# A change to a kernel

A Trainium2 kernel in raw Bass. Each change is traced through the code before it is run; then its result is given, and at the end why.

## The inputs

The reference program's inputs, by name, type and shape:

~~~text
L0_attn_a_x: float32 [2, 512, 256]
L0_attn_a_block_values: float32 [128, 64, 64, 16]
L0_attn_a_cols: int32 [128]
L0_attn_a_rows: int32 [128]
L0_attn_b_Wq: float32 [2048, 256]
L0_attn_b_Wk: float32 [512, 256]
L0_attn_b_Wv: float32 [512, 256]
L0_attn_b_Wo: float32 [256, 2048]
L0_attn_b_q_scale: float32 [128]
L0_attn_b_k_scale: float32 [128]
L0_ffn_gate_w: float32 [16, 256]
L0_ffn_w13: float32 [16, 352, 256]
L0_ffn_w2: float32 [16, 256, 176]
L0_ffn_sw13: float32 [704, 256]
L0_ffn_sw2: float32 [256, 352]
~~~

## The kernel

This version passes the check below. Parts that the changes do not touch are left out, as marked.

~~~python
from contextlib import ExitStack
import concourse.bass as bass
from concourse import mybir
F32 = mybir.dt.float32
F32R = mybir.dt.float32r
BF16 = mybir.dt.bfloat16
I32 = mybir.dt.int32
ALU = mybir.AluOpType
ACT = mybir.ActivationFunctionType
AX_X = mybir.AxisListType.X
P = 128
B, C, D = 2, 512, 256
NT = B * C // P
GC = C // P
KH = D // P
NBLK, BS, KS = 128, 64, 16
NCB = C // BS
NST = KS // 2
HO = BS // 2
XPITCH = 272
NE, EI, TOPK = 16, 176, 6
NRT = NE * EI // P
SI = 2 * EI
SHARED = (SI - 2 * P, P, P)
NSH = len(SHARED)
NTILE = NSH + NRT
HALF = B * C // 2
HT = NT // 2
NH, NKV, HD = 16, 4, 128
REP = NH // NKV
NU = B * REP
NQ = C // P
POFF = [P * (j * (j + 1) // 2) for j in range(NQ + 1)]
TOFF = [P * sum(NQ - i for i in range(k)) for k in range(NQ + 1)]
FIRST_W2 = KH * 2 * SHARED[0]
LN_EPS = 1e-5
QK_EPS = 1e-6
MASKED = -1e30
def keep_busy(t, pm, bank, count):
    for _ in range(count):
        t.matmul(bank[:], pm["zeros"][:, 0:P], pm["zeros"][:], start=True, stop=True)
def layernorm_factors(tag, cm, pm):
    stats, moments, var_eps, rstd, X = (pm[n] for n in ("stats", "moments", "var_eps", "rstd", "X"))
    s = {n: cm(f"{tag}_{n}") for n in ("stats_done", "moments_done", "var_ready", "rstd_ready")}
    def statistics(v, tiles):
        for t in tiles:
            v.bn_stats(stats[:, t, :], X[:, t, :]).then_inc(s["stats_done"], 1)
    def variances(v, half, count):
        part = slice(half * HT, half * HT + HT)
        v.wait_ge(s["stats_done"], count)
        for t in range(half * HT, half * HT + HT):
            v.bn_aggr(moments[:, t, :], stats[:, t, :]).then_inc(s["moments_done"], 1)
        v.wait_ge(s["moments_done"], half * HT + HT)
        v.tensor_scalar(var_eps[:, part], moments[:, part, 1], LN_EPS, None, ALU.add).then_inc(s["var_ready"], 1)
    def powers(g, half):
        part = slice(half * HT, half * HT + HT)
# ... lines 57 to 59 left out
    return dict(statistics=statistics, variances=variances, powers=powers, rstd_ready=s["rstd_ready"])
def layernorm_engines(tag, factors, early, busy, ctx, nc, cm, pm, ps):
    sb = lambda n, s, d: ctx.enter_context(nc.sbuf_tensor(f"{tag}_{n}", s, d))
# ... lines 63 to 66 left out
    X = pm["X"]
    def vector(v, between=None):
        def normalize(half):
            v.wait_ge(factors["rstd_ready"], half + 1)
            for t in range(half * HT, half * HT + HT):
                v.tensor_scalar(xn[:, t, :], X[:, t, :], moments[:, t, 0:1], rstd[:, t:t + 1],
                                ALU.subtract, ALU.mult).then_inc(s["xn_ready"], 1)
        def low_half(half):
            for kh in range(KH):
# ... lines 76 to 78 left out
                v.tensor_tensor(xt_lo[:, kh, dst], ps[4 + b][:], xt_hi[:, kh, dst].bitcast(F32),
                                ALU.subtract).then_inc(s["xt_lo_done"], 1)
        normalize(0)
        if not early:
# ... lines 83 to 104 left out
            a.activation(xt_hi[:, kh, half * HALF:half * HALF + HALF], ps[4 + b][:], ACT.Copy)\
             .then_inc(s["xt_hi_done"], 1)
    return xt_hi, xt_lo, s["xt_hi_done"], s["xt_lo_done"], dict(vector=vector, tensor=tensor, scalar=scalar)
def conv_phase(nc, cm, pm, ps, ins, wconv, following, prefetch):
    with ExitStack() as ctx:
        sb = lambda n, s, d: ctx.enter_context(nc.sbuf_tensor(f"cv_{n}", s, d))
        x_dup = sb("x_dup", [P, B, NCB, D], F32)
        xc_hi, xc_lo = sb("xc_hi", [P, NCB, B, XPITCH], F32R), sb("xc_lo", [P, NCB, B, XPITCH], F32R)
        raw = [sb(f"raw{i}", [P, HO * P], F32) for i in range(4)]
        ws_hi = [sb(f"ws_hi{i}", [P, NCB * NCB, BS], F32R) for i in range(2)]
        ws_lo = [sb(f"ws_lo{i}", [P, NCB * NCB, BS], F32R) for i in range(2)]
        colrow = sb("colrow", [P, 2], I32)
        colrow_f = sb("colrow_f", [P, 2], F32)
        pair = sb("pair", [P, 1], F32)
        high = sb("high", [P, 1], F32)
        pair_iota, pair_iota_f = sb("pair_iota", [P, NCB * NCB], I32), sb("pair_iota_f", [P, NCB * NCB], F32)
        onehot = sb("onehot", [P, NCB * NCB], F32)
        ones = pm["ones"]
        zeros = pm["zeros"]
        any_high = sb("any_high", [1, 1], I32)
        stats, moments = sb("stats", [P, B * NCB, 6], F32), sb("moments", [P, B * NCB, 2], F32)
        var_eps, rstd = sb("var_eps", [P, B * NCB], F32), sb("rstd", [P, B * NCB], F32)
        s = {n: cm(f"cv_{n}") for n in (
            "x_in", "zeros_ready", "ones_ready", "xd_in", "cr_in", "iota_done", "const_done", "cr_conv", "pair_part", "pair_ready", "onehot_ready",
            "count_ready", "flag_ready", "stats_done", "moments_done", "var_ready", "rstd_ready", "xn_ready",
            "pads_ready", "xc_hi_done", "xc_lo_done", "summed", "ws_hi_done", "ws_lo_done", "ws_free", "conv_done",
            "x_added")}
        raw_in = [cm(f"cv_raw_in{i}") for i in range(4)]
        PARTS = (4, 2, 2, 2)
        first_in = [[cm(f"cv_first_in{i}_{q}") for q in range(n)] for i, n in enumerate(PARTS)]
        X = pm["X"]
        block = ctx.enter_context(nc.Block())
        WARM = 32
        BANKS = 4
        LAST_ORDER = (2, 3, 0, 1)
        OB = HO // BANKS
        @block.sync
        def _(sp):
            sp.dma_start(colrow[:, 0:1], ins["cols"].rearrange("(n a) -> n a", a=1)).then_inc(s["cr_in"], 16)
            sp.dma_start(colrow[:, 1:2], ins["rows"].rearrange("(n a) -> n a", a=1)).then_inc(s["cr_in"], 16)
            for b in range(B):
                for k in range(2):
                    sp.dma_start(x_dup[k * BS:(k + 1) * BS, b, :, :],
                                 ins["x"][b].rearrange("(c i) t -> i c t", i=BS)).then_inc(s["xd_in"], 16)
            for h in range(4):
                n = HO * P // PARTS[h]
                for q in range(PARTS[h]):
                    part = slice(q * n, (q + 1) * n)
                    sp.dma_start(raw[h][:, part], wconv[h][:, part]).then_inc(first_in[h][q], 16)
            with sp.Fori(1, NST // 2) as i:
                for h in range(4):
                    sp.wait_ge(s["summed"], i * 4 * BANKS + (h - 4 + 1) * BANKS)
                    sp.dma_start(raw[h][:], wconv[bass.ds(i * 4 + h, 1)].rearrange("a n f -> (a n) f"))\
                      .then_inc(raw_in[h], 16)
            sp.dma_start(X[:], ins["x"].rearrange("b (g p) t -> p (b g) t", p=P)).then_inc(s["x_in"], 16)
            prefetch[0](sp)
        @block.scalar
        def _(a):
            def round_input(b, k):
                a.wait_ge(s["pads_ready"], 2)
                a.wait_ge(s["xn_ready"], NCB * (b + 1))
                lo = KS - 1 - k
                a.activation(xc_hi[k * BS:(k + 1) * BS, :, b, lo:lo + D], x_dup[k * BS:(k + 1) * BS, b, :, :],
                             ACT.Copy).then_inc(s["xc_hi_done"], 1)
            def round_stage(st, slot, banks=range(2 * BANKS)):
                if 0 in banks:
                    a.wait_ge(s["ws_free"], st + 1)
                for q in banks:
                    a.wait_ge(s["summed"], st * 2 * BANKS + q + 1)
                    h, bk = divmod(q, BANKS)
                    o0 = h * HO + bk * OB
                    a.activation(ws_hi[slot][:, :, o0:o0 + OB].rearrange("p c o -> p o c"),
                                 ps[bk][:].rearrange("p (o c) -> p o c", o=OB), ACT.Copy)\
                     .then_inc(s["ws_hi_done"], 1)
            round_stage(0, 0, range(0, 4))
            round_input(0, 0)
            round_stage(0, 0, range(4, 5))
            round_input(0, 1)
            round_stage(0, 0, range(5, 7))
            round_input(1, 0)
            round_stage(0, 0, range(7, 8))
            round_stage(1, 1, range(0, 1))
            round_input(1, 1)
            round_stage(1, 1, range(1, 8))
            with a.Fori(1, NST // 2) as i:
                for u in range(2):
                    round_stage(i * 2 + u, u)
        def split_input(engine, b, k):
            lo = KS - 1 - k
            engine.wait_ge(s["xc_hi_done"], 2 * b + k + 1)
            engine.tensor_tensor(xc_lo[k * BS:(k + 1) * BS, :, b, lo:lo + D], x_dup[k * BS:(k + 1) * BS, b, :, :],
                                 xc_hi[k * BS:(k + 1) * BS, :, b, lo:lo + D].bitcast(F32),
                                 ALU.subtract).then_inc(s["xc_lo_done"], 1)
        @block.gpsimd
        def _(g):
            g.iota(pair_iota[:], pattern=[[1, NCB * NCB]], base=0, channel_multiplier=0).then_inc(s["iota_done"], 1)
            g.memset(pm["minus_half"][:], -0.5).then_inc(s["const_done"], 1)
            g.memset(pm["ident"][:], 0.0).then_inc(s["const_done"], 1)
            g.memset(pm["ident_b"][:], 0.0).then_inc(s["const_done"], 1)
            g.memset(pm["causal"][:], 0.0).then_inc(s["const_done"], 1)
            for x in (xc_hi, xc_lo):
                g.memset(x[:, :, :, 0:KS - 1].bitcast(F32), 0.0).then_inc(s["pads_ready"], 1)
            g.wait_ge(s["const_done"], 4)
            for m in (pm["ident"], pm["ident_b"]):
                g.affine_select(out=m[:], in_=m[:], compare_op=ALU.not_equal, fill=1.0, base=0,
                                pattern=[[-1, P]], channel_multiplier=1)
            g.affine_select(out=pm["causal"][:], in_=pm["causal"][:], compare_op=ALU.is_ge, fill=MASKED, base=0,
                            pattern=[[-1, P]], channel_multiplier=1)
            for b in range(B):
                part = slice(b * NCB, (b + 1) * NCB)
                g.wait_ge(s["var_ready"], b + 1)
                g.tensor_tensor(rstd[:, part], var_eps[:, part], pm["minus_half"][:, part], ALU.pow)\
                 .then_inc(s["rstd_ready"], 1)
            g.wait_ge(s["rstd_ready"], B)
            for b in range(B):
                split_input(g, b, 1)
            g.wait_ge(s["xc_lo_done"], 2 * B)
            following["powers"](g, 0)
        @block.vector
        def _(v):
            v.memset(zeros[:], 0.0).then_inc(s["zeros_ready"], 1)
            v.memset(ones[:], 1.0).then_inc(s["ones_ready"], 1)
            v.wait_ge(s["cr_in"], 32)
            v.tensor_copy(colrow_f[:], colrow[:]).then_inc(s["cr_conv"], 1)
            v.wait_ge(s["iota_done"], 1)
            v.tensor_copy(pair_iota_f[:], pair_iota[:]).then_inc(s["cr_conv"], 1)
            v.wait_ge(s["cr_conv"], 2)
            v.scalar_tensor_tensor(out=pair[:], in0=colrow_f[:, 0:1], scalar=float(NCB), in1=colrow_f[:, 1:2],
                                   op0=ALU.mult, op1=ALU.add).then_inc(s["pair_part"], 1)
            v.tensor_tensor(high[:], colrow_f[:, 0:1], colrow_f[:, 1:2], ALU.max).then_inc(s["pair_part"], 1)
            v.wait_ge(s["pair_part"], 2)
            v.tensor_scalar(onehot[:], pair_iota_f[:], pair[:, 0:1], None, ALU.is_equal).then_inc(s["onehot_ready"], 1)
            v.tensor_scalar(high[:], high[:], float(NCB // 2), None, ALU.is_ge).then_inc(s["pair_ready"], 1)
            v.wait_ge(s["count_ready"], 1)
            v.tensor_scalar(any_high[:], ps[0][0:1, 0:1], 0.5, None, ALU.is_ge).then_inc(s["flag_ready"], 1)
            def low_stage(st, slot, banks=range(2 * BANKS)):
                for q in banks:
                    v.wait_ge(s["ws_hi_done"], st * 2 * BANKS + q + 1)
                    h, bk = divmod(q, BANKS)
                    o0 = h * HO + bk * OB
                    v.tensor_tensor(ws_lo[slot][:, :, o0:o0 + OB].rearrange("p c o -> p o c"),
                                    ps[bk][:].rearrange("p (o c) -> p o c", o=OB),
                                    ws_hi[slot][:, :, o0:o0 + OB].bitcast(F32).rearrange("p c o -> p o c"),
                                    ALU.subtract).then_inc(s["ws_lo_done"], 1)
            v.wait_ge(s["xd_in"], 64)
            for b in range(B):
                tiles = range(b * NCB, (b + 1) * NCB)
                for n in tiles:
                    v.bn_stats(stats[:, n, :], x_dup[:, b, n % NCB, :]).then_inc(s["stats_done"], 1)
                for n in tiles:
                    v.wait_ge(s["stats_done"], n + 1)
                    v.bn_aggr(moments[:, n, :], stats[:, n, :]).then_inc(s["moments_done"], 1)
                v.wait_ge(s["moments_done"], (b + 1) * NCB)
                part = slice(b * NCB, (b + 1) * NCB)
                v.tensor_scalar(var_eps[:, part], moments[:, part, 1], LN_EPS, None, ALU.add)\
                 .then_inc(s["var_ready"], 1)
            low_stage(0, 0, range(3))
            for b in range(B):
                v.wait_ge(s["rstd_ready"], b + 1)
                for c in range(NCB):
                    n = b * NCB + c
                    v.tensor_scalar(x_dup[:, b, c, :], x_dup[:, b, c, :], moments[:, n, 0:1], rstd[:, n:n + 1],
                                    ALU.subtract, ALU.mult).then_inc(s["xn_ready"], 1)
                low_stage(0, 0, range(3 + b, 4 + b))
            low_stage(0, 0, range(5, 6))
            split_input(v, 0, 0)
            low_stage(0, 0, range(6, 8))
            split_input(v, 1, 0)
            low_stage(1, 1)
            with v.Fori(1, NST // 2) as i:
                for u in range(2):
                    low_stage(i * 2 + u, u)
            v.wait_ge(s["x_in"], 16)
            for n, r in enumerate(LAST_ORDER):
                v.wait_ge(s["conv_done"], n + 1)
                dst = X[:].rearrange("p (b g) t -> p g b t", b=B)[:, r]
                v.tensor_tensor(dst, dst, ps[4 + r][:].rearrange("p (b t) -> p b t", b=B), ALU.add)\
# ... lines 282 to 287 left out
        def _(t):
            t.wait_ge(s["zeros_ready"], 1)
            def open_accumulators(steps):
                for n in steps:
                    t.matmul(ps[4 + n % GC][:], zeros[:, 0:P], zeros[:], start=n < GC, stop=False)
            open_accumulators(range(2 * GC))
            t.wait_ge(s["pair_ready"], 1)
            t.wait_ge(s["ones_ready"], 1)
            t.matmul(ps[0][0:1, 0:1], high[:, 0:1], ones[:, 0:1], start=True, stop=True).then_inc(s["count_ready"], 1)
            open_accumulators(range(2 * GC, WARM))
            t.sem_inc(s["ws_free"], 2)
            def sum_blocks(st, slot, use, first):
                for h in range(2):
                    if use is not None:
                        t.wait_ge(raw_in[2 * slot + h], 16 * use)
                    for bk in range(BANKS):
                        if use is None:
                            t.wait_ge(first_in[2 * slot + h][bk * PARTS[2 * slot + h] // BANKS], 16)
                        if not (first and h == 0):
                            t.wait_ge(s["ws_lo_done"], st * 2 * BANKS + (h - 1) * BANKS + bk + 1)
                        for o in range(OB):
                            w0 = (bk * OB + o) * P
                            m = t.matmul(ps[bk][:, o * NCB * NCB:(o + 1) * NCB * NCB],
                                         raw[2 * slot + h][:, w0:w0 + P], onehot[:], start=True, stop=True)
                        m.then_inc(s["summed"], 1)
            def products(slot, c, r, tap):
                w = c * NCB + 2 * r
                hi, lo = (x[:, c, :, bass.ds(tap, D)] for x in (xc_hi, xc_lo))
                w_hi, w_lo = (x[slot][:, w:w + 2, :].rearrange("p c o -> p (c o)") for x in (ws_hi, ws_lo))
                for lhs, rhs in ((w_hi, hi), (w_lo, hi), (w_hi, lo)):
                    t.matmul(ps[4 + r][:], lhs, rhs, start=False, stop=False)
            def convolve(st, slot, last=False):
                t.wait_ge(s["ws_lo_done"], (st + 1) * 2 * BANKS)
                with t.If(flag != 0):
                    for c in range(NCB):
                        for r in range(GC):
                            if c >= NCB // 2 or r >= GC // 2:
                                products(slot, c, r, st * 2)
                if not last:
                    for c in range(NCB // 2):
                        for r in range(GC // 2):
                            products(slot, c, r, st * 2)
                else:
                    for r in LAST_ORDER:
                        if r < GC // 2:
                            for c in range(NCB // 2):
                                products(slot, c, r, st * 2)
                        t.matmul(ps[4 + r][:], zeros[:, 0:P], zeros[:], start=False,
                                 stop=True).then_inc(s["conv_done"], 1)
            t.wait_ge(s["onehot_ready"], 1)
            t.wait_ge(s["flag_ready"], 1)
            sum_blocks(0, 0, None, True)
            sum_blocks(1, 1, None, False)
            flag = t.value_load(any_high[0:1, 0:1], min_val=0, max_val=1)
            t.wait_ge(s["xc_lo_done"], 2 * B)
            with t.Fori(0, NST // 2 - 1) as i:
                for u in range(2):
                    convolve(i * 2 + u, u)
                    t.sem_inc(s["ws_free"], 1)
                    sum_blocks(i * 2 + u + 2, u, i + 1, False)
            for u in range(2):
                convolve(NST - 2 + u, u, last=u == 1)
            keep_busy(t, pm, ps[1], 8)
def ffn_phase(nc, cm, pm, ps, ins, tag, factors, early, prefetched, following, prefetch, out):
    with ExitStack() as ctx:
        sb = lambda n, s, d: ctx.enter_context(nc.sbuf_tensor(f"{tag}_{n}", s, d))
        xt_hi, xt_lo, xt_hi_done, xt_done, ln = layernorm_engines(tag, factors, early, (8, 4), ctx, nc, cm, pm, ps)
        WC = KH * 2 * P
# ... lines 356 to 367 left out
        NEP = NE + 2
# ... lines 369 to 377 left out
        LOGITS_T, LOGITS, TOKEN_WEIGHTS = 0, 2, 3
        LOGITS_COPIED, EXPONENTS = 0, 3
        SHIFTED = 2
        w_in = [cm(f"{tag}_w_in{i}") for i in range(2)]
        X = pm["X"]
        pg, pu, py = ps[0:4:2], ps[1:4:2], ps[4:8]
        block = ctx.enter_context(nc.Block())
        @block.sync
        def _(sp):
            def load(m, slot, w13, w2, rows):
                sp.dma_start(wraw[slot][:, 0:KH * 2 * rows], w13).then_inc(w_in[slot], 16)
                sp.dma_start(wraw[slot][0:rows, WC:WC + D], w2).then_inc(w_in[slot], 16)
            r0 = SHARED[0]
            for m in range(1, NSH):
                rows = SHARED[m]
                load(m, m % 2, ins[f"sw13_{m}"], ins["sw2"][r0:r0 + rows, :], rows)
                r0 += rows
            if prefetch is not None:
                sp.wait_ge(s["w2_lo_done"], 1)
                prefetch[0](sp)
            with sp.Fori(0, NRT // 2) as i:
                for u in range(2):
                    sp.wait_ge(s["w2_lo_done"], i * 2 + (NSH + u - 1))
                    load(None, (NSH + u) % 2, ins["w13"][bass.ds(i * 2 + u, 1)].rearrange("a p f -> (a p) f"),
                         ins["w2"][bass.ds(i * 2 + u, 1)].rearrange("a p f -> (a p) f"), P)
            if out is not None:
                for q in range(4):
                    sp.wait_ge(s["x_added"], q + 1)
                    b, g0 = divmod(2 * q, GC)
                    sp.dma_start(out[b].rearrange("(g p) t -> p g t", p=P)[:, g0:g0 + 2, :],
                                 X[:, 2 * q:2 * q + 2, :]).then_inc(s["out_done"], 16)
                sp.wait_ge(s["out_done"], 64)
# ... lines 410 to 413 left out
        def columns(part):
            return (slice(0, HALF), 0) if part is None else (slice(part * HALF // 2, (part + 1) * HALF // 2), part)
# ... lines 416 to 537 left out
            def spread(x, n=NE):
                return x[:].unsqueeze(2).to_broadcast([P, NT, n])
# ... lines 540 to 715 left out
def attention_phase(nc, cm, pm, ps, ins, factors, prefetched, following, prefetch):
    with ExitStack() as ctx:
        sb = lambda n, s, d: ctx.enter_context(nc.sbuf_tensor(f"at_{n}", s, d))
        xt_hi, xt_lo, _, xt_done, ln = layernorm_engines("at", factors, False, (8, 9), ctx, nc, cm, pm, ps)
        GW = (REP + 2) * HD
# ... lines 721 to 746 left out
        X = pm["X"]
# ... lines 748 to 750 left out
        S_BANK = ((0, 0), (0, P), (1, 0), (2, 0))
        QSUM_COL = 3 * P
        Q_BANK, T_BANK, O_BANK = 3, 4, 7
        Y_BANKS = {False: (4, 5, 6, 7), True: (3, 0, 6, 7)}
        KV_BANK = (3, 0, 1, 2)
        T_CUTS = (0, TOFF[1], TOFF[2], TOFF[4])
        block = ctx.enter_context(nc.Block())
        def steps_of(k):
            return (k if k < NU else None, k - 1 if 1 <= k <= NU else None, k - 2 if 2 <= k <= NU else None,
                    k + 1 if k + 1 < NU else None)
        @block.sync
        def _(sp):
            sp.dma_start(raw_q, ins["wqkv"][0].rearrange("p (k f) -> p k f", k=KH)[:, :, 0:REP * HD])\
              .then_inc(s["w_in"], 16)
            sp.dma_start(scales[:, 0:1], ins["q_scale"].rearrange("(d a) -> d a", a=1)).then_inc(s["scale_in"], 16)
            sp.dma_start(scales[:, 1:2], ins["k_scale"].rearrange("(d a) -> d a", a=1)).then_inc(s["scale_in"], 16)
            sp.dma_start(oraw[:], ins["wo"][0]).then_inc(s["o_in"], 16)
            sp.wait_ge(s["wkv_lo_done"], 1)
            prefetch[0](sp)
            with sp.Fori(1, NKV) as g:
                sp.wait_ge(s["wq_lo_done"], g)
                sp.dma_start(wraw[:], ins["wqkv"][bass.ds(g, 1)].rearrange("a p f -> (a p) f")).then_inc(s["w_in"], 16)
                sp.wait_ge(s["wo_lo_done"], g)
                sp.dma_start(oraw[:], ins["wo"][bass.ds(g, 1)].rearrange("a p f -> (a p) f")).then_inc(s["o_in"], 16)
# ... lines 775 to 869 left out
        def _(p):
            def low_kv_weights(g):
                p.wait_ge(s["wkv_hi_done"], g + 1)
                p.tensor_tensor(wkv_lo[:], first_kv if isinstance(g, int) else raw_kv, wkv_hi[:].bitcast(F32), ALU.subtract).then_inc(s["wkv_lo_done"], 1)
            def low_q_weights(g):
                p.wait_ge(s["wq_hi_done"], g + 1)
                p.tensor_tensor(wq_lo[:], raw_q, wq_hi[:].bitcast(F32), ALU.subtract).then_inc(s["wq_lo_done"], 1)
            low_kv_weights(0)
            factors["powers"](p, 1)
            low_q_weights(0)
            def key_factors(g):
                for b in range(B):
                    part = slice(b * NQ, (b + 1) * NQ)
                    p.wait_ge(s["ksum_eps_done"], g * B + (b + 1))
                    p.tensor_tensor(krs[:, part], ksum_eps[:, part], pm["minus_half"][:, part], ALU.pow)\
                     .then_inc(s["krs_done"], 1)
            def query_factor(g, u):
                p.wait_ge(s["qsum_done"], g * NU + (u + 1))
                p.tensor_tensor(qrs[:, u % 2, :], qsum[:, u % 2, :], pm["minus_half"][:, 0:NQ], ALU.pow)\
                 .then_inc(s["qrs_done"], 1)
            def group(g, last):
                for u in range(1, NU):
                    query_factor(g, u)
                    if u == 2:
                        p.wait_ge(s["wo_hi_done"], g + 1)
                        p.tensor_tensor(wo_lo[:].rearrange("p h d -> p (h d)"), oraw[:],
                                        wo_hi[:].rearrange("p h d -> p (h d)").bitcast(F32), ALU.subtract)\
                         .then_inc(s["wo_lo_done"], 1)
                    if u == 4 and not last:
                        low_kv_weights(g + 1)
                if not last:
                    low_q_weights(g + 1)
                    key_factors(g + 1)
                    query_factor(g + 1, 0)
            key_factors(0)
            query_factor(0, 0)
            with p.Fori(0, NKV - 1) as g:
                group(g, False)
            group(NKV - 1, True)
            following["powers"](p, 0)
# ... lines 910 to 1223 left out
def build(nc, ins, out):
    with ExitStack() as ctx:
        cm = lambda n: ctx.enter_context(nc.semaphore(n))
        sb = lambda n, s, d: ctx.enter_context(nc.sbuf_tensor(n, s, d))
        ps = [ctx.enter_context(nc.psum_tensor(f"bank{i}", [P, 512], F32)) for i in range(8)]
        pm = {
            "X": sb("X", [P, NT, D], F32),
            "ident": sb("ident", [P, P], F32),
            "ident_b": sb("ident_b", [P, P], BF16),
            "causal": sb("causal", [P, P], BF16),
            "zeros": sb("zeros", [P, B * D], BF16),
# ... lines 1235 to 1243 left out
        factors = [layernorm_factors(tag, cm, pm) for tag in ("f1", "at", "f2")]
        first_in = cm("first_in")
        def first_ffn(sp, with_gate):
            if with_gate:
                sp.dma_start(pm["gate_w"][:], ins["gate_w"]).then_inc(first_in, 16)
            rows = SHARED[0]
            sp.dma_start(pm["first_w"][:, 0:KH * 2 * rows], ins["sw13_0"]).then_inc(first_in, 16)
            sp.dma_start(pm["first_w"][0:rows, FIRST_W2:FIRST_W2 + D], ins["sw2"][0:rows, :]).then_inc(first_in, 16)
        def first_attention(sp):
            sp.dma_start(pm["first_w"][:, 0:KH * 2 * HD].rearrange("p (k f) -> p k f", k=KH),
                         ins["wqkv"][0].rearrange("p (k f) -> p k f", k=KH)[:, :, REP * HD:(REP + 2) * HD])\
              .then_inc(first_in, 16)
        prefetch = [(lambda sp: first_ffn(sp, True), lambda e: e.wait_ge(first_in, 48)),
                    (first_attention, lambda e: e.wait_ge(first_in, 64)),
                    (lambda sp: first_ffn(sp, False), lambda e: e.wait_ge(first_in, 96))]
        conv_phase(nc, cm, pm, ps, ins, ins["wconv"], factors[0], prefetch[0])
        ffn_phase(nc, cm, pm, ps, ins, "f1", factors[0], True, prefetch[0], factors[1], prefetch[1], None)
        attention_phase(nc, cm, pm, ps, ins, factors[1], prefetch[1], factors[2], prefetch[2])
        ffn_phase(nc, cm, pm, ps, ins, "f2", factors[2], False, prefetch[2], None, None, out)
def kernel(**inputs):
# ... lines 1264 to 1269 left out
    layouts = {
        "x": a["attn_a_x"],
        "cols": a["attn_a_cols"],
        "rows": a["attn_a_rows"],
        "wconv": a["attn_a_block_values"].reshape(NBLK, 2, HO, BS, NST, 2).transpose(4, 1, 0, 2, 5, 3)
                 .reshape(2 * NST, NBLK, HO * P),
        "gate_w": a["ffn_gate_w"].reshape(NE, KH, P).transpose(2, 1, 0).reshape(P, KH * NE),
        "w13": routed13.transpose(1, 2, 0, 3, 4).reshape(2, NRT, P, KH, P).transpose(1, 4, 3, 0, 2)
               .reshape(NRT, P, KH * 2 * P),
# ... lines 1279 to 1288 left out
    for m, rows in enumerate(SHARED):
# ... lines 1290 to 1292 left out
    arrays, ins = {}, {}
    for name, value in layouts.items():
        value = np.ascontiguousarray(value)
        arrays[f"in_{name}"] = value
        ins[name] = nc.dram_tensor(f"in_{name}", value.shape, mybir.dt.from_np(value.dtype), kind="ExternalInput").ap()
    out = nc.dram_tensor("out", (B, C, D), F32, kind="ExternalOutput").ap()
# ... lines 1299 to 1301 left out
~~~

## The check

Each version is built for the chip and then run in the instruction-level simulator with its race detector on. The run must end, and the outputs must be finite and agree with the reference within bounds. A version can fail by a data race, a semaphore race, a deadlock, NaN or inf, wrong values, a read of memory that it has not written, or a refusal by the build. The simulator fills memory that was never written with NaN and refuses most reads of bytes that still belong to an earlier tile.

## Change 1, to the kernel above

~~~diff
--- before.py
+++ after.py
@@ -16,8 +16,9 @@
 NBLK, BS, KS = 128, 64, 16
 NCB = C // BS
 NST = KS // 2
-HO = BS // 2
 XPITCH = 272
+NPE, ND = 5, 3
+CO, OB, DB = 16, 8, 8
 NE, EI, TOPK = 16, 176, 6
 NRT = NE * EI // P
 SI = 2 * EI
@@ -105,57 +106,99 @@
             a.activation(xt_hi[:, kh, half * HALF:half * HALF + HALF], ps[4 + b][:], ACT.Copy)\
              .then_inc(s["xt_hi_done"], 1)
     return xt_hi, xt_lo, s["xt_hi_done"], s["xt_lo_done"], dict(vector=vector, tensor=tensor, scalar=scalar)
-def conv_phase(nc, cm, pm, ps, ins, wconv, following, prefetch):
+def conv_phase(nc, cm, pm, ps, ins, following, prefetch):
     with ExitStack() as ctx:
         sb = lambda n, s, d: ctx.enter_context(nc.sbuf_tensor(f"cv_{n}", s, d))
-        x_dup = sb("x_dup", [P, B, NCB, D], F32)
+        NW = NCB * NCB
+        CHUNK = CO * P
+        DROW = ND * BS
+        NDC = NBLK // DB
+        shared = sb("shared", [P, 3 * DB * DROW], F32)
+        x_dup = shared[:, 0:B * NCB * D].rearrange("p (b c t) -> p b c t", b=B, c=NCB)
+        raw_d = [shared[:, i * DB * DROW:(i + 1) * DB * DROW].rearrange("p (n f) -> p n f", n=DB) for i in range(3)]
         xc_hi, xc_lo = sb("xc_hi", [P, NCB, B, XPITCH], F32R), sb("xc_lo", [P, NCB, B, XPITCH], F32R)
-        raw = [sb(f"raw{i}", [P, HO * P], F32) for i in range(4)]
-        ws_hi = [sb(f"ws_hi{i}", [P, NCB * NCB, BS], F32R) for i in range(2)]
-        ws_lo = [sb(f"ws_lo{i}", [P, NCB * NCB, BS], F32R) for i in range(2)]
+        raw = [sb(f"raw{i}", [P, CHUNK], F32) for i in range(3)]
+        ws_hi = [sb(f"ws_hi{i}", [P, NW, BS], F32R) for i in range(2)]
+        ws_lo = [sb(f"ws_lo{i}", [P, NW, BS], F32R) for i in range(2)]
+        acc = sb("acc", [P, NW, DROW], F32)
         colrow = sb("colrow", [P, 2], I32)
         colrow_f = sb("colrow_f", [P, 2], F32)
+        line = sb("line", [1, 2, NBLK], I32)
+        line_f = sb("line_f", [1, 2, NBLK], F32)
+        line_pair = sb("line_pair", [1, NBLK], I32)
         pair = sb("pair", [P, 1], F32)
         high = sb("high", [P, 1], F32)
-        pair_iota, pair_iota_f = sb("pair_iota", [P, NCB * NCB], I32), sb("pair_iota_f", [P, NCB * NCB], F32)
-        onehot = sb("onehot", [P, NCB * NCB], F32)
+        pair_iota, pair_iota_f = sb("pair_iota", [P, NW], I32), sb("pair_iota_f", [P, NW], F32)
+        onehot = sb("onehot", [P, NW], F32)
         ones = pm["ones"]
         zeros = pm["zeros"]
         any_high = sb("any_high", [1, 1], I32)
         stats, moments = sb("stats", [P, B * NCB, 6], F32), sb("moments", [P, B * NCB, 2], F32)
         var_eps, rstd = sb("var_eps", [P, B * NCB], F32), sb("rstd", [P, B * NCB], F32)
         s = {n: cm(f"cv_{n}") for n in (
-            "x_in", "zeros_ready", "ones_ready", "xd_in", "cr_in", "iota_done", "const_done", "cr_conv", "pair_part", "pair_ready", "onehot_ready",
+            "x_in", "zeros_ready", "ones_ready", "cr_in", "line_in", "iota_done", "const_done",
+            "cr_conv", "pair_part", "pair_ready", "onehot_ready", "acc_zeroed", "added",
             "count_ready", "flag_ready", "stats_done", "moments_done", "var_ready", "rstd_ready", "xn_ready",
-            "pads_ready", "xc_hi_done", "xc_lo_done", "summed", "ws_hi_done", "ws_lo_done", "ws_free", "conv_done",
+            "pads_ready", "xc_hi_done", "xc_lo_v", "xc_lo_g", "summed", "ws_hi_done", "ws_lo_done", "ws_free", "conv_done",
             "x_added")}
-        raw_in = [cm(f"cv_raw_in{i}") for i in range(4)]
-        PARTS = (4, 2, 2, 2)
-        first_in = [[cm(f"cv_first_in{i}_{q}") for q in range(n)] for i, n in enumerate(PARTS)]
+        xd_in = [cm(f"cv_xd_in{b}") for b in range(B)]
+        raw_in = [cm(f"cv_raw_in{i}") for i in range(3)]
+        raw_d_in = [cm(f"cv_raw_d_in{i}") for i in range(3)]
+        first_in = [cm(f"cv_first_in{q}") for q in range(CO // OB)]
         X = pm["X"]
         block = ctx.enter_context(nc.Block())
-        WARM = 32
+        WARM = 22
         BANKS = 4
+        SB = BS // OB
+        CB = CO // OB
         LAST_ORDER = (2, 3, 0, 1)
-        OB = HO // BANKS
+        PIECES = 4
+        PW = NW // PIECES
+        def splits_before(st):
+            return st * SB if st < NPE else NPE * SB + (st - NPE) * PIECES
         @block.sync
         def _(sp):
+            def blocks_first(c):
+                if c >= 3:
+                    sp.wait_ge(s["summed"], (c - 2) * CB)
+                sp.dma_start(raw[c % 3][:], ins["wconv"][c]).then_inc(raw_in[c % 3], 16)
+            def taps_first(d):
+                if d >= 3:
+                    sp.wait_ge(s["added"], 2 + 2 * DB * (d - 2))
+                else:
+                    sp.wait_ge(s["xc_lo_v"], 1 if d == 0 else B)
+                    sp.wait_ge(s["xc_lo_g"], 1 if d == 0 else B)
+                sp.dma_start(raw_d[d % 3], ins["wtaps"][d].rearrange("p (n f) -> p n f", n=DB)).then_inc(raw_d_in[d % 3], 16)
+            def input_copies(b):
+                for k in range(2):
+                    sp.dma_start(x_dup[k * BS:(k + 1) * BS, b, :, :],
+                                 ins["x"][b].rearrange("(c i) t -> i c t", i=BS)).then_inc(xd_in[b], 16)
             sp.dma_start(colrow[:, 0:1], ins["cols"].rearrange("(n a) -> n a", a=1)).then_inc(s["cr_in"], 16)
             sp.dma_start(colrow[:, 1:2], ins["rows"].rearrange("(n a) -> n a", a=1)).then_inc(s["cr_in"], 16)
-            for b in range(B):
-                for k in range(2):
-                    sp.dma_start(x_dup[k * BS:(k + 1) * BS, b, :, :],
-                                 ins["x"][b].rearrange("(c i) t -> i c t", i=BS)).then_inc(s["xd_in"], 16)
-            for h in range(4):
-                n = HO * P // PARTS[h]
-                for q in range(PARTS[h]):
-                    part = slice(q * n, (q + 1) * n)
-                    sp.dma_start(raw[h][:, part], wconv[h][:, part]).then_inc(first_in[h][q], 16)
-            with sp.Fori(1, NST // 2) as i:
-                for h in range(4):
-                    sp.wait_ge(s["summed"], i * 4 * BANKS + (h - 4 + 1) * BANKS)
-                    sp.dma_start(raw[h][:], wconv[bass.ds(i * 4 + h, 1)].rearrange("a n f -> (a n) f"))\
-                      .then_inc(raw_in[h], 16)
+            for q in range(CB):
+                part = slice(q * CHUNK // CB, (q + 1) * CHUNK // CB)
+                sp.dma_start(raw[0][:, part], ins["wconv"][0][:, part]).then_inc(first_in[q], 16)
+            blocks_first(1)
+            sp.dma_start(line[:, 0, :], ins["cols"].rearrange("(a n) -> a n", a=1)).then_inc(s["line_in"], 16)
+            sp.dma_start(line[:, 1, :], ins["rows"].rearrange("(a n) -> a n", a=1)).then_inc(s["line_in"], 16)
+            input_copies(0)
+            blocks_first(2)
+            blocks_first(3)
+            input_copies(1)
+            for c in range(4, 8):
+                blocks_first(c)
+            taps_first(0)
+            blocks_first(8)
+            taps_first(1)
+            taps_first(2)
+            blocks_first(9)
+            blocks_first(10)
+            taps_first(3)
+            for c, tail in ((11, (4,)), (12, (5,)), (13, (6,)), (14, (7, 8)), (15, (9,)), (16, (10,)), (17, (11,)),
+                            (18, (12, 13, 14)), (19, (15,))):
+                blocks_first(c)
+                for d in tail:
+                    taps_first(d)
             sp.dma_start(X[:], ins["x"].rearrange("b (g p) t -> p (b g) t", p=P)).then_inc(s["x_in"], 16)
             prefetch[0](sp)
         @block.scalar
@@ -166,38 +209,45 @@
                 lo = KS - 1 - k
                 a.activation(xc_hi[k * BS:(k + 1) * BS, :, b, lo:lo + D], x_dup[k * BS:(k + 1) * BS, b, :, :],
                              ACT.Copy).then_inc(s["xc_hi_done"], 1)
-            def round_stage(st, slot, banks=range(2 * BANKS)):
+            def round_banks(st, banks=range(SB)):
+                slot = st % 2
                 if 0 in banks:
                     a.wait_ge(s["ws_free"], st + 1)
                 for q in banks:
-                    a.wait_ge(s["summed"], st * 2 * BANKS + q + 1)
-                    h, bk = divmod(q, BANKS)
-                    o0 = h * HO + bk * OB
-                    a.activation(ws_hi[slot][:, :, o0:o0 + OB].rearrange("p c o -> p o c"),
-                                 ps[bk][:].rearrange("p (o c) -> p o c", o=OB), ACT.Copy)\
+                    a.wait_ge(s["summed"], st * SB + q + 1)
+                    a.activation(ws_hi[slot][:, :, q * OB:(q + 1) * OB],
+                                 ps[q % BANKS][:].rearrange("p (w o) -> p w o", o=OB), ACT.Copy)\
                      .then_inc(s["ws_hi_done"], 1)
-            round_stage(0, 0, range(0, 4))
+            def round_sums(st):
+                slot, e = st % 2, st - NPE
+                a.wait_ge(s["ws_free"], st + 1)
+                a.wait_ge(s["added"], 2 + 2 * NBLK)
+                for q in range(PIECES):
+                    a.activation(ws_hi[slot][:, q * PW:(q + 1) * PW, :],
+                                 acc[:, q * PW:(q + 1) * PW, e * BS:(e + 1) * BS], ACT.Copy).then_inc(s["ws_hi_done"], 1)
+            round_banks(0, range(0, 8))
+            round_banks(1, range(0, 1))
             round_input(0, 0)
-            round_stage(0, 0, range(4, 5))
+            round_banks(1, range(1, 2))
             round_input(0, 1)
-            round_stage(0, 0, range(5, 7))
+            round_banks(1, range(2, 4))
             round_input(1, 0)
-            round_stage(0, 0, range(7, 8))
-            round_stage(1, 1, range(0, 1))
+            round_banks(1, range(4, 5))
             round_input(1, 1)
-            round_stage(1, 1, range(1, 8))
-            with a.Fori(1, NST // 2) as i:
-                for u in range(2):
-                    round_stage(i * 2 + u, u)
-        def split_input(engine, b, k):
+            round_banks(1, range(5, 8))
+            for st in range(2, NPE):
+                round_banks(st)
+            for st in range(NPE, NST):
+                round_sums(st)
+        def split_input(engine, b, k, done):
             lo = KS - 1 - k
             engine.wait_ge(s["xc_hi_done"], 2 * b + k + 1)
             engine.tensor_tensor(xc_lo[k * BS:(k + 1) * BS, :, b, lo:lo + D], x_dup[k * BS:(k + 1) * BS, b, :, :],
                                  xc_hi[k * BS:(k + 1) * BS, :, b, lo:lo + D].bitcast(F32),
-                                 ALU.subtract).then_inc(s["xc_lo_done"], 1)
+                                 ALU.subtract).then_inc(done, 1)
         @block.gpsimd
         def _(g):
-            g.iota(pair_iota[:], pattern=[[1, NCB * NCB]], base=0, channel_multiplier=0).then_inc(s["iota_done"], 1)
+            g.iota(pair_iota[:], pattern=[[1, NW]], base=0, channel_multiplier=0).then_inc(s["iota_done"], 1)
             g.memset(pm["minus_half"][:], -0.5).then_inc(s["const_done"], 1)
             g.memset(pm["ident"][:], 0.0).then_inc(s["const_done"], 1)
             g.memset(pm["ident_b"][:], 0.0).then_inc(s["const_done"], 1)
@@ -212,13 +262,15 @@
                             pattern=[[-1, P]], channel_multiplier=1)
             for b in range(B):
                 part = slice(b * NCB, (b + 1) * NCB)
+                g.memset(acc[:, b * NW // 2:(b + 1) * NW // 2, :], 0.0).then_inc(s["acc_zeroed"], 1)
                 g.wait_ge(s["var_ready"], b + 1)
                 g.tensor_tensor(rstd[:, part], var_eps[:, part], pm["minus_half"][:, part], ALU.pow)\
                  .then_inc(s["rstd_ready"], 1)
             g.wait_ge(s["rstd_ready"], B)
             for b in range(B):
-                split_input(g, b, 1)
-            g.wait_ge(s["xc_lo_done"], 2 * B)
+                split_input(g, b, 1, s["xc_lo_g"])
+            g.wait_ge(s["xc_lo_v"], B)
+            g.wait_ge(s["xc_lo_g"], B)
             following["powers"](g, 0)
         @block.vector
         def _(v):
@@ -237,43 +289,87 @@
             v.tensor_scalar(high[:], high[:], float(NCB // 2), None, ALU.is_ge).then_inc(s["pair_ready"], 1)
             v.wait_ge(s["count_ready"], 1)
             v.tensor_scalar(any_high[:], ps[0][0:1, 0:1], 0.5, None, ALU.is_ge).then_inc(s["flag_ready"], 1)
-            def low_stage(st, slot, banks=range(2 * BANKS)):
+            def low_banks(st, banks=range(SB)):
+                slot = st % 2
                 for q in banks:
-                    v.wait_ge(s["ws_hi_done"], st * 2 * BANKS + q + 1)
-                    h, bk = divmod(q, BANKS)
-                    o0 = h * HO + bk * OB
-                    v.tensor_tensor(ws_lo[slot][:, :, o0:o0 + OB].rearrange("p c o -> p o c"),
-                                    ps[bk][:].rearrange("p (o c) -> p o c", o=OB),
-                                    ws_hi[slot][:, :, o0:o0 + OB].bitcast(F32).rearrange("p c o -> p o c"),
+                    v.wait_ge(s["ws_hi_done"], st * SB + q + 1)
+                    v.tensor_tensor(ws_lo[slot][:, :, q * OB:(q + 1) * OB],
+                                    ps[q % BANKS][:].rearrange("p (w o) -> p w o", o=OB),
+                                    ws_hi[slot][:, :, q * OB:(q + 1) * OB].bitcast(F32),
                                     ALU.subtract).then_inc(s["ws_lo_done"], 1)
-            v.wait_ge(s["xd_in"], 64)
-            for b in range(B):
-                tiles = range(b * NCB, (b + 1) * NCB)
-                for n in tiles:
+            def low_sums(st):
+                slot, e = st % 2, st - NPE
+                for q in range(PIECES):
+                    v.wait_ge(s["ws_hi_done"], splits_before(st) + q + 1)
+                    v.tensor_tensor(ws_lo[slot][:, q * PW:(q + 1) * PW, :],
+                                    acc[:, q * PW:(q + 1) * PW, e * BS:(e + 1) * BS],
+                                    ws_hi[slot][:, q * PW:(q + 1) * PW, :].bitcast(F32),
+                                    ALU.subtract).then_inc(s["ws_lo_done"], 1)
+            def add_blocks(d):
+                _, pairs = nc.values_load_multi_w_load_instructions(
+                    line_pair[0:1, d * DB:(d + 1) * DB], engines=[mybir.EngineType.DVE], min_val=0, max_val=NW - 1,
+                    skip_runtime_bounds_check_because="columns and rows are numbers of channel blocks, 0 to 7 each")
+                v.wait_ge(raw_d_in[d % 3], 16 * (d // 3 + 1))
+                for n in range(DB):
+                    for k in range(2):
+                        v.wait_ge(s["added"], (d * DB + n) * 2 + k + 1)
+                        part = slice(k * DROW // 2, (k + 1) * DROW // 2)
+                        dst = acc[:, bass.ds(pairs[n], 1), part].rearrange("p a f -> p (a f)")
+                        v.tensor_tensor(dst, dst, raw_d[d % 3][:, n, part], ALU.add).then_inc(s["added"], 1)
+            def statistics(b):
+                v.wait_ge(xd_in[b], 32)
+                for n in range(b * NCB, (b + 1) * NCB):
                     v.bn_stats(stats[:, n, :], x_dup[:, b, n % NCB, :]).then_inc(s["stats_done"], 1)
-                for n in tiles:
+            def variances(b):
+                for n in range(b * NCB, (b + 1) * NCB):
                     v.wait_ge(s["stats_done"], n + 1)
                     v.bn_aggr(moments[:, n, :], stats[:, n, :]).then_inc(s["moments_done"], 1)
                 v.wait_ge(s["moments_done"], (b + 1) * NCB)
                 part = slice(b * NCB, (b + 1) * NCB)
                 v.tensor_scalar(var_eps[:, part], moments[:, part, 1], LN_EPS, None, ALU.add)\
                  .then_inc(s["var_ready"], 1)
-            low_stage(0, 0, range(3))
-            for b in range(B):
+            def normalize(b):
                 v.wait_ge(s["rstd_ready"], b + 1)
                 for c in range(NCB):
                     n = b * NCB + c
                     v.tensor_scalar(x_dup[:, b, c, :], x_dup[:, b, c, :], moments[:, n, 0:1], rstd[:, n:n + 1],
                                     ALU.subtract, ALU.mult).then_inc(s["xn_ready"], 1)
-                low_stage(0, 0, range(3 + b, 4 + b))
-            low_stage(0, 0, range(5, 6))
-            split_input(v, 0, 0)
-            low_stage(0, 0, range(6, 8))
-            split_input(v, 1, 0)
-            low_stage(1, 1)
-            with v.Fori(1, NST // 2) as i:
-                for u in range(2):
-                    low_stage(i * 2 + u, u)
+            low_banks(0, range(0, 2))
+            statistics(0)
+            variances(0)
+            low_banks(0, range(2, 4))
+            v.wait_ge(s["line_in"], 32)
+            v.tensor_copy(line_f[:], line[:]).then_inc(s["cr_conv"], 1)
+            v.wait_ge(s["cr_conv"], 3)
+            v.scalar_tensor_tensor(out=line_pair[:], in0=line_f[:, 0, :], scalar=float(NCB), in1=line_f[:, 1, :],
+                                   op0=ALU.mult, op1=ALU.add).then_inc(s["cr_conv"], 1)
+            low_banks(0, range(4, 6))
+            normalize(0)
+            low_banks(0, range(6, 7))
+            statistics(1)
+            variances(1)
+            low_banks(0, range(7, 8))
+            low_banks(1, range(0, 1))
+            normalize(1)
+            low_banks(1, range(1, 2))
+            split_input(v, 0, 0, s["xc_lo_v"])
+            low_banks(1, range(2, 5))
+            split_input(v, 1, 0, s["xc_lo_v"])
+            low_banks(1, range(5, 8))
+            v.sem_inc(s["added"], 2)
+            v.wait_ge(s["cr_conv"], 4)
+            v.wait_ge(s["acc_zeroed"], 2)
+            d = 0
+            for st in range(2, NPE):
+                for _ in range(2 if st == 2 else 1):
+                    add_blocks(d)
+                    d += 1
+                for q in range(0, SB, 2):
+                    low_banks(st, range(q, q + 2))
+                    add_blocks(d)
+                    d += 1
+            for st in range(NPE, NST):
+                low_sums(st)
             v.wait_ge(s["x_in"], 16)
             for n, r in enumerate(LAST_ORDER):
                 v.wait_ge(s["conv_done"], n + 1)
@@ -296,57 +392,62 @@
             t.matmul(ps[0][0:1, 0:1], high[:, 0:1], ones[:, 0:1], start=True, stop=True).then_inc(s["count_ready"], 1)
             open_accumulators(range(2 * GC, WARM))
             t.sem_inc(s["ws_free"], 2)
-            def sum_blocks(st, slot, use, first):
-                for h in range(2):
-                    if use is not None:
-                        t.wait_ge(raw_in[2 * slot + h], 16 * use)
-                    for bk in range(BANKS):
-                        if use is None:
-                            t.wait_ge(first_in[2 * slot + h][bk * PARTS[2 * slot + h] // BANKS], 16)
-                        if not (first and h == 0):
-                            t.wait_ge(s["ws_lo_done"], st * 2 * BANKS + (h - 1) * BANKS + bk + 1)
-                        for o in range(OB):
-                            w0 = (bk * OB + o) * P
-                            m = t.matmul(ps[bk][:, o * NCB * NCB:(o + 1) * NCB * NCB],
-                                         raw[2 * slot + h][:, w0:w0 + P], onehot[:], start=True, stop=True)
-                        m.then_inc(s["summed"], 1)
+            def sum_blocks(st):
+                for q in range(SB):
+                    c, part = st * (BS // CO) + q // CB, q % CB
+                    if c > 0 and part == 0:
+                        t.wait_ge(raw_in[c % 3], 16 * (c // 3 + (c % 3 > 0)))
+                    if st * SB + q >= BANKS:
+                        t.wait_ge(s["ws_lo_done"], st * SB + q - BANKS + 1)
+                    if c == 0:
+                        t.wait_ge(first_in[part], 16)
+                    for o in range(OB):
+                        w0 = (part * OB + o) * P
+                        m = t.matmul(ps[q % BANKS][:].rearrange("p (w o) -> p w o", o=OB)[:, :, o],
+                                     raw[c % 3][:, w0:w0 + P], onehot[:], start=True, stop=True)
+                    m.then_inc(s["summed"], 1)
             def products(slot, c, r, tap):
                 w = c * NCB + 2 * r
                 hi, lo = (x[:, c, :, bass.ds(tap, D)] for x in (xc_hi, xc_lo))
                 w_hi, w_lo = (x[slot][:, w:w + 2, :].rearrange("p c o -> p (c o)") for x in (ws_hi, ws_lo))
                 for lhs, rhs in ((w_hi, hi), (w_lo, hi), (w_hi, lo)):
                     t.matmul(ps[4 + r][:], lhs, rhs, start=False, stop=False)
-            def convolve(st, slot, last=False):
-                t.wait_ge(s["ws_lo_done"], (st + 1) * 2 * BANKS)
+            def high_products(st):
                 with t.If(flag != 0):
                     for c in range(NCB):
                         for r in range(GC):
                             if c >= NCB // 2 or r >= GC // 2:
-                                products(slot, c, r, st * 2)
-                if not last:
-                    for c in range(NCB // 2):
-                        for r in range(GC // 2):
-                            products(slot, c, r, st * 2)
-                else:
-                    for r in LAST_ORDER:
-                        if r < GC // 2:
-                            for c in range(NCB // 2):
-                                products(slot, c, r, st * 2)
-                        t.matmul(ps[4 + r][:], zeros[:, 0:P], zeros[:], start=False,
-                                 stop=True).then_inc(s["conv_done"], 1)
+                                products(st % 2, c, r, st * 2)
+            def convolve(st):
+                t.wait_ge(s["ws_lo_done"], splits_before(st + 1) if st < NPE else splits_before(st) + PIECES // 2)
+                for c in range(NCB // 2):
+                    for r in range(GC // 2):
+                        products(st % 2, c, r, st * 2)
+                t.wait_ge(s["ws_lo_done"], splits_before(st + 1))
+                high_products(st)
+                t.sem_inc(s["ws_free"], 1)
+            def convolve_last(st):
+                t.wait_ge(s["ws_lo_done"], splits_before(st + 1))
+                high_products(st)
+                for r in LAST_ORDER:
+                    if r < GC // 2:
+                        for c in range(NCB // 2):
+                            products(st % 2, c, r, st * 2)
+                    t.matmul(ps[4 + r][:], zeros[:, 0:P], zeros[:], start=False,
+                             stop=True).then_inc(s["conv_done"], 1)
             t.wait_ge(s["onehot_ready"], 1)
             t.wait_ge(s["flag_ready"], 1)
-            sum_blocks(0, 0, None, True)
-            sum_blocks(1, 1, None, False)
+            sum_blocks(0)
+            sum_blocks(1)
             flag = t.value_load(any_high[0:1, 0:1], min_val=0, max_val=1)
-            t.wait_ge(s["xc_lo_done"], 2 * B)
-            with t.Fori(0, NST // 2 - 1) as i:
-                for u in range(2):
-                    convolve(i * 2 + u, u)
-                    t.sem_inc(s["ws_free"], 1)
-                    sum_blocks(i * 2 + u + 2, u, i + 1, False)
-            for u in range(2):
-                convolve(NST - 2 + u, u, last=u == 1)
+            t.wait_ge(s["xc_lo_v"], B)
+            t.wait_ge(s["xc_lo_g"], B)
+            for st in range(NPE - 2):
+                convolve(st)
+                sum_blocks(st + 2)
+            for st in range(NPE - 2, NST - 1):
+                convolve(st)
+            convolve_last(NST - 1)
             keep_busy(t, pm, ps[1], 8)
 def ffn_phase(nc, cm, pm, ps, ins, tag, factors, early, prefetched, following, prefetch, out):
     with ExitStack() as ctx:
@@ -1256,7 +1357,7 @@
         prefetch = [(lambda sp: first_ffn(sp, True), lambda e: e.wait_ge(first_in, 48)),
                     (first_attention, lambda e: e.wait_ge(first_in, 64)),
                     (lambda sp: first_ffn(sp, False), lambda e: e.wait_ge(first_in, 96))]
-        conv_phase(nc, cm, pm, ps, ins, ins["wconv"], factors[0], prefetch[0])
+        conv_phase(nc, cm, pm, ps, ins, factors[0], prefetch[0])
         ffn_phase(nc, cm, pm, ps, ins, "f1", factors[0], True, prefetch[0], factors[1], prefetch[1], None)
         attention_phase(nc, cm, pm, ps, ins, factors[1], prefetch[1], factors[2], prefetch[2])
         ffn_phase(nc, cm, pm, ps, ins, "f2", factors[2], False, prefetch[2], None, None, out)
@@ -1271,8 +1372,10 @@
         "x": a["attn_a_x"],
         "cols": a["attn_a_cols"],
         "rows": a["attn_a_rows"],
-        "wconv": a["attn_a_block_values"].reshape(NBLK, 2, HO, BS, NST, 2).transpose(4, 1, 0, 2, 5, 3)
-                 .reshape(2 * NST, NBLK, HO * P),
+        "wconv": a["attn_a_block_values"].reshape(NBLK, BS // CO, CO, BS, NST, 2)[:, :, :, :, 0:NPE]
+                 .transpose(4, 1, 0, 2, 5, 3).reshape(NPE * (BS // CO), NBLK, CO * P),
+        "wtaps": a["attn_a_block_values"].reshape(NBLK // DB, DB, BS, BS, NST, 2)[:, :, :, :, NPE:]
+                 .transpose(0, 5, 3, 1, 4, 2).reshape(NBLK // DB, P, DB * ND * BS),
         "gate_w": a["ffn_gate_w"].reshape(NE, KH, P).transpose(2, 1, 0).reshape(P, KH * NE),
         "w13": routed13.transpose(1, 2, 0, 3, 4).reshape(2, NRT, P, KH, P).transpose(1, 4, 3, 0, 2)
                .reshape(NRT, P, KH * 2 * P),
~~~

### Trace

1. Hunks in order.
- Constants: `HO` goes; `NPE, ND = 5, 3`, `CO, OB, DB = 16, 8, 8`.
- Buffers: `shared` [P, 4608] F32 carries `x_dup` and `raw_d[0..2]`; three `raw` [P, 2048]; new `acc` [P, 64, 192], `line`, `line_f`, `line_pair`; semaphores `added`, `acc_zeroed`, `line_in`, `xc_lo_v`, `xc_lo_g`, `xd_in[b]`, `raw_d_in`.
- Sync: `blocks_first` c = 1..19, `taps_first` d = 0..15.
- Scalar: `round_banks` (stages 0–4, `ps[0..3]`), `round_sums` (5–7, from `acc`).
- GpSimd: memset of `acc`, split counts.
- Vector: `low_banks`, `low_sums`, `add_blocks` with register offsets.
- Tensor: `sum_blocks` with strided PSUM output, `convolve` split in two.
- `build`, layouts: `wconv`, `wtaps`.

2. Space per partition: `shared` 18432, `xc_hi`+`xc_lo` 34816, `raw` 24576, `ws` 65536, `acc` 49152: 192512. Before: 16384+34816+65536+65536 = 182272. Growth 10240, plus `line`, `line_f`, `line_pair` 2560 and about 1350 of small tiles, gives about 196400. Printed `pm`: 8192+512+256+256+1024 = 10240, total about 206700. The Trainium skill, SBUF — State Buffer, gives about 208 KiB (212992) usable, leaving about 6300 bytes. `first_w` is written up to `FIRST_W2 + D` = 640 columns and read up to 512 in attention, so 2560 bytes or more at fp32; `ones`, `minus_half`, `gate_w` and the statistics are declared in left-out lines of `build`. The total cannot be completed; the margin is thin but positive on the printed lines.

3. Aliasing in `shared`. `x_dup` batch 0 is elements 0–2047, batch 1 is 2048–4095. `raw_d[0]` is 0–1535, `raw_d[1]` 1536–3071, `raw_d[2]` 3072–4607. Can a tap load overwrite `x_dup` early? d = 0 waits `xc_lo_v >= 1` and `xc_lo_g >= 1`, each counted by one engine, so both are batch 0 splits; each split waited `xc_hi_done`, which covers the scalar reads. d = 1, 2 wait for both counts at 2. Both batches are dead by then.

4. Tap slot reuse. `added` starts at 2 and gains 16 per d. d = 3 waits 2+16·1 = 18, the end of d = 0; d = 15 waits 2+16·13 = 210, the end of d = 12, slot 0. Vector waits `raw_d_in[d % 3] >= 16*(d//3+1)`: d = 3 gives 32, d = 15 gives 96, one DMA in flight per slot. These counts agree.

5. Ordering inside `add_blocks`. Let j = (d·8+n)·2+k. The wait is `added >= j + 1`, that is 2 + (j−1): adds 0..j−2 complete. Add j−1 touches the other `part` half, columns 0–95 against 96–191, so even with equal `pairs` the two are disjoint, and add j−2 on the same half is complete. j = 0 waits 1, j = 1 waits 2, both met by `v.sem_inc(s["added"], 2)`; j = 255 waits 256. Does that sequencer increment mix with engine increments? It precedes every add on the same queue, and j = 2 waits 3, reachable only with add 0 finished. `acc` is zeroed before, by `wait_ge(s["acc_zeroed"], 2)`; `line_pair` by `cr_conv >= 4`. Number of calls: 6+5+5 = 16 = `NDC`, final count 258 = `2 + 2 * NBLK`, which `round_sums` waits for. Whether the builder accepts the register-offset destination, the int32 output of `scalar_tensor_tensor` and sixteen loads of eight registers: the Trainium skill does not say; this stays open.

6. `raw` slots. c = 4·st + q//2. c = 3 waits `summed >= 2` (chunk 0 done); c = 19 waits 34, chunk 16, slot 1. Tensor waits: c = 1 gives 16, c = 3 gives 16 (chunk 0 used `first_in`), c = 4 gives 32, c = 6 gives 32, c = 19 gives 16·7 = 112, the seventh load of slot 1 (1, 4, …, 19). `summed` rides on the last matmul, and the Trainium skill, TensorE: Matmul & The Clock Gate, states matmuls complete in program order.

7. PSUM banks 0–3. Bank `q % 4` is rewritten after `ws_lo_done >= st*8+q-3`, the vector read four steps back, which itself followed the scalar read by `ws_hi_done`. Eight matmuls each with `start=True` write columns o, o+8, …, o+504. The Trainium skill, PSUM — Partial Sum Buffer, states that the start flag clears bits and not data, so interleaved columns survive, and nothing accumulates here. The `any_high` read of `ps[0]` precedes through `flag_ready`. All 512 columns are written before `summed` rises.

8. `ws` slots. `ws_free` is 2, then +1 per `convolve`. `round_sums(5)` waits 6, after `convolve(3)` on slot 1; `round_sums(7)` waits 8, after `convolve(5)`. This increment is a `t.sem_inc` after matmuls, not a completion signal by the PSUM page's warning. For stages 2–4 the overwrite also waits `summed`, raised by later matmuls, which closes it. For stages 5–7 `round_sums` has only `ws_free` and `added`; no matmul completion lies between `convolve(3)`'s reads of `ws_hi[1]` and the activation that writes it. `added >= 258` comes from vector, after `low_banks(4, 6..7)`, which follows `sum_blocks(4)`, issued after `convolve(2)` but before `convolve(3)`. So the write of `ws_hi[1]` in `round_sums(5)` is ordered against the reads in `products(1, …)` of `convolve(3)` only by the sequencer increment. The same holds for stages 6 and 7, and for `ws_lo` in `low_sums`.

9. Was that gap covered before? In the old code every `round_stage` waited `summed` of a `sum_blocks` issued after the freeing `convolve`, so completion was implied. The removed `sum_blocks` for stages 5–7 took that wait with it. The gap is new: a write-after-read between ScalarE and in-flight TensorE reads, with `added` probably already met, so the activation starts right at the increment.

10. Partial wait in `convolve`. For st = 5 it waits 40+2 = 42: pieces 0, 1, w 0–31. Low products use w = c·8+2r, c ≤ 3, r ≤ 1, at most 27. High products wait 44. Totals reach 52 for st = 7, which vector delivers.

11. Deadlock. Sync `taps_first(0)` needs the vector splits, needing `low_banks(1, 1)`, `summed >= 10`, chunk 4: issued earlier. `xc_lo_v = 2` needs bank 12, chunk 6: issued. `taps_first(3)` needs only d = 0. Stage 2: `taps_first(5)` waits d = 2, which follows banks 16–17, chunk 8: issued. `taps_first(8)` waits d = 5 after banks 22–23, chunk 11. `taps_first(14)` waits d = 11, before stage 4's banks; `taps_first(15)` waits d = 12 after chunk 16. `blocks_first(19)` needs chunk 16 summed, needing `ws_lo_done` 30, after d = 9, loaded. No cycle forms.

12. Layouts. `wtaps` is (chunk, k, i, n, stage, o): partition (k i), free n then 192 = (e, o), matching `acc[:, w, e*BS:(e+1)*BS]` and the (k, i) partitions from `wconv`. Pair index cols·8+rows equals `pair`. Values agree.

13. Weighing. Counts, layouts and liveness close. Build doubts in steps 2 and 5 are possible but unshown. The gap of step 8 stands in the printed lines on every schedule: no completion event orders `convolve(3)`'s reads before `round_sums(5)`'s write. The forecast is a data race on `ws_hi[1]`, with the reservation that the detector may credit `t.sem_inc` with the earlier matmuls.

Verdict before the run: it fails with a data race (chance of passing: 40 in 100).

### Result

The version failed with a data race.

~~~text
RaceCondition: Single-core race (core 0)
WRITE(cv_ws_hi1) without proper synchronization with prior op READ(cv_ws_hi1) which is PE instruction #418, but this WRITE is only synchronized with PE instructions through #415.
Prior Instruction I-3593 :  PE Matmult out=[dt.float32@bank4_set:[[512, 128], [1, 512]]] in=[dt.float32r@cv_xc_lo_set+6:[[4352, 128], [272, 2], [1, 256]], dt.float32r@cv_ws_hi1_set:[[4096, 128], [1, 128]]] start_tensor_calc=False stop_tensor_calc=False tile_size=(128, 128) tile_position=(0, 0) 
Current Instruction I-238 : ACT Activation wait:S[cv_added]>=258 out=[dt.float32r@cv_ws_hi1_set:[[4096, 128], [1, 1024]]] in=[dt.float32@cv_acc_set:[[12288, 128], [192, 16], [1, 64]], 0, 1, 0] func=ActivationFunctionType.Copy  update:S[cv_ws_hi_done]++1
~~~

## Trying a fix

Step 8 found it: PE #418 reads `cv_ws_hi1` at `cv_xc_lo_set+6`, tap 6 of `convolve(3)`; I-238, waiting `cv_added` 258, is `round_sums(5)`, ordered only through #415. A completing matmul must raise `ws_free`; placed after the conditional products, it covers stages 5–7.

~~~diff
--- before.py
+++ after.py
@@ -426,5 +426,5 @@
                 t.wait_ge(s["ws_lo_done"], splits_before(st + 1))
                 high_products(st)
-                t.sem_inc(s["ws_free"], 1)
+                t.matmul(ps[4][:], zeros[:, 0:P], zeros[:], start=False, stop=False).then_inc(s["ws_free"], 1)
             def convolve_last(st):
                 t.wait_ge(s["ws_lo_done"], splits_before(st + 1))
~~~

Matmuls complete in order, so the zero product's increment follows every read of the slot, with or without the conditional products. It adds zero to an open accumulator, and the counts of `ws_free` stay 2 plus one per `convolve`. Vector's `ws_lo` writes follow through `ws_hi_done`. Mixing the opening `sem_inc` with engine increments resembles `added`. The main risk is a fault in the stages 5–7 or later that the stopped run never reached. Chance of passing: 86 in 100.

The patched version passed the check.

The pass confirms that completion order on `ws_free` was what the program lacked, in the build and the simulator; the patched version was not run on a chip. The patch cures the fault and keeps the whole change. It adds one zero product per `convolve`, seven in all, each over all 512 columns of `ps[4]`. The opening `t.sem_inc(s["ws_free"], 2)` follows no reader of a `ws` slot and needs no mending.

## Why change 1 failed

The Trainium skill, PSUM — Partial Sum Buffer, gives the deciding rule: a sequencer-side increment waits only for earlier instructions to be dispatched, so an increment that signals completion belongs on the engine instruction itself or on a drain. Before the change, the `summed` wait in `round_stage` hid the weak `t.sem_inc`. By the same rule a chip is exposed too, since weights could be overwritten under unfinished matmuls (not run).

The trace in hindsight. Steps 8 and 9 decided it and hold. Two details are off, and neither carries a conclusion. In step 11, `ws_lo_done` 30 comes after d = 8, since `low_banks(3, …)` handles banks 28 and 29 just before `add_blocks(9)`. In step 2, the small tiles sum to 1436 bytes, not about 1350. The failing run settles step 13's reservation: the detector did not credit `t.sem_inc` with the earlier matmuls. The patched version differs from the failing one only in that line, so the space margin of step 2, which rested on left-out lines of `build`, and the builder doubts of step 5 close for the build and the simulator. The gap at stages 6 and 7 and on `ws_lo` was not reported; it hangs on the same increment and is gone from the patched version.

To carry over. When a change removes or replaces the producer of some stages, list the waits that go with it and check that the waits left before each overwrite still, together, imply completion of the readers. A wait on a `sem_inc` placed after matmuls does not do so alone; a wait on an increment carried by a later matmul does.
